# A change to a kernel

A Trainium2 kernel in Tile for eight cores. Each change is traced through the code before it is run; then its result is given, and at the end why.

## The inputs

From the reference program:

~~~python
kernel_name = 'mk_vit_tower_cls_d1_tok_img512_r4_3752cc'
~~~

The reference program's inputs, by name, type and shape, before any split over the cores:

~~~text
x: bfloat16 [64, 2, 104, 104]
cls_tok: bfloat16 [1, 1, 128]
L0_tok_gamma: bfloat16 [10, 104, 104]
L0_tok_beta: bfloat16 [10, 104, 104]
L0_tok_W: bfloat16 [128, 10, 8, 8]
L0_tok_b: bfloat16 [128]
L0_attn_Wq: bfloat16 [64, 128]
L0_attn_Wk: bfloat16 [64, 128]
L0_attn_Wv: bfloat16 [128, 128]
L0_attn_Wgk1: bfloat16 [16, 128]
L0_attn_Wgk2: bfloat16 [64, 16]
L0_attn_bgk2: bfloat16 [64]
L0_attn_gnorm_w: bfloat16 [32]
L0_attn_Wg: bfloat16 [128, 128]
L0_attn_Wo: bfloat16 [128, 128]
L0_ffn_router_w: bfloat16 [128, 8]
L0_ffn_w1: bfloat16 [8, 128, 512]
L0_ffn_b1: bfloat16 [8, 512]
L0_ffn_w2: bfloat16 [8, 512, 128]
L0_ffn_b2: bfloat16 [8, 128]
L0_ffn_gamma: bfloat16 [8, 128]
L0_ffn_beta: bfloat16 [8, 128]
~~~

## The kernel

This version passes the check below.

~~~python
import concourse.bass as bass
from concourse import mybir
from contextlib import ExitStack
BF = mybir.dt.bfloat16
F32 = mybir.dt.float32
U32 = mybir.dt.uint32
AF = mybir.ActivationFunctionType
OP = mybir.AluOpType
AX = mybir.AxisListType
NB = 8
T = 170
CHUNKS = ((0, 1, 2), (4, 5, 6), (3, 7))
NCH = len(CHUNKS)
CM = 3 * T
HC = 85
NPIX = 10 * 104 * 104
ALLAX = ("core_a", "core_b", "hbm")
def input_shard_spec():
    return {"x": (ALLAX, None, None, None)}
def kernel(tc, ins, outs):
    nc = tc.nc
    out = outs[0]
    with ExitStack() as st:
        cpool = st.enter_context(tc.sbuf_pool(name="const", bufs=1))
        wpool = st.enter_context(tc.sbuf_pool(name="work", bufs=2))
        pp = st.enter_context(tc.psum_pool(name="pp", bufs=2))
        def ctile(shape, dt, name):
            return cpool.tile(shape, dt, name=name)
        def ts(o, i, s1, s2, o0, o1=OP.bypass):
            nc.vector.tensor_scalar(o, i, s1, s2, o0, o1)
        ET = mybir.EngineType
        prologue = ExitStack()
        prologue.enter_context(tc.manual_schedule(engines={ET.PE, ET.Activation, ET.DVE, ET.Pool, ET.SP}))
        nc.scalar.preload_act_table_set("natural_log_exp_and_others")
        x = ins["x"]
        xt = ctile([104, 104, 104], BF, "xt")
        nc.vector.memset(xt[0:40, 0, :], 0.0)
        nc.vector.memset(xt[64:104, 103, :], 0.0)
        wtok = ctile([128, 640], BF, "wtok")
        nc.scalar.dma_start(out=wtok[:], in_=ins["L0_tok_W"].rearrange("e c i j -> e (c i j)"))
        gmk = ctile([104, 26, 104], BF, "gmk")
        gam = wpool.tile([104, 26, 104], BF, name="gam", tag="A")
        def dma_gb(eng, t, p0, nm, g):
            eng.dma_start(out=t[p0 + 8 * g:p0 + 8 * g + 8], in_=ins[nm][2 * g:2 * g + 2].rearrange("c (q i) w -> i (c q) w", i=8))
        xfl = x.rearrange("b c h w -> (b c h w)")
        shifts = [(0, 0), (4, -4), (4, 4), (-4, -4), (-4, 4)]
        def dma_x(bh):
            for g, (dr, dw) in enumerate(shifts):
                p0 = 64 * bh + 8 * g
                qa = 1 if (dr < 0 and bh == 0) else 0
                qb = 103 if (dr > 0 and bh == 1) else 104
                base = (bh * 104 + qa) * 832 + dr * 104 + dw
                nc.sync.dma_start(out=xt[p0:p0 + 8, qa:qb, :], in_=xfl[base:base + (qb - qa) * 832].rearrange("(q i w) -> i q w", i=8, w=104))
                wd, ws = max(0, -dw), max(0, dw)
                if qa:
                    nc.sync.dma_start(out=xt[p0 + 4:p0 + 8, 0, wd:wd + 100], in_=x[0, 0, 0:4, ws:ws + 100])
                if qb == 103:
                    nc.sync.dma_start(out=xt[p0:p0 + 4, 103, wd:wd + 100], in_=x[NB - 1, 1, 100:104, ws:ws + 100])
        for g in range(5):
            dma_gb(nc.scalar if g % 2 else nc.sync, gmk, 0, "L0_tok_gamma", g)
        xs = wpool.tile([128, 13, 104], BF, name="xs", tag="hid", bufs=2)
        nc.scalar.dma_start(out=xs[:], in_=x.rearrange("b c (k r) w -> (b c k) r w", r=13))
        dma_x(0)
        for g in range(5):
            dma_gb(nc.sync, gam, 0, "L0_tok_gamma", g)
        for g in range(5):
            dma_gb(nc.sync, gam, 64, "L0_tok_beta", g)
        for g in range(5):
            dma_gb(nc.sync, gmk, 64, "L0_tok_gamma", g)
        dma_x(1)
        ident = ctile([128, 128], BF, "ident")
        nc.gpsimd.memset(ident[:], 0.0)
        nc.gpsimd.affine_select(out=ident[:], in_=ident[:], pattern=[[-1, 128]], compare_op=OP.not_equal, fill=1.0, base=0, channel_multiplier=1)
        pi = ctile([128, 1], U32, "pi")
        nc.gpsimd.iota(pi[:], pattern=[[0, 1]], base=0, channel_multiplier=1)
        wc = wpool.tile([128, 8, 2, 104], BF, name="wc", tag="hid", bufs=2)
        nc.gpsimd.memset(wc[:, :, :, 40:64], 0.0)
        def ldw(name, shape, src, eng=nc.gpsimd):
            t = ctile(shape, BF, name)
            eng.dma_start(out=t[:], in_=src)
            return t
        tokb = ldw("tokb", [128, 1], ins["L0_tok_b"].rearrange("(e a) -> e a", a=1))
        cls = ldw("cls", [128, 1], ins["cls_tok"].rearrange("a b e -> e (a b)"))
        wgk1 = ldw("wgk1", [16, 128], ins["L0_attn_Wgk1"][:, :])
        wgk2 = ldw("wgk2", [64, 16], ins["L0_attn_Wgk2"][:, :])
        wq = ldw("wq", [64, 128], ins["L0_attn_Wq"][:, :])
        wk = ldw("wk", [64, 128], ins["L0_attn_Wk"][:, :])
        wv = ldw("wv", [128, 128], ins["L0_attn_Wv"][:, :])
        wg = ldw("wg", [128, 128], ins["L0_attn_Wg"][:, :])
        wo = ldw("wo", [128, 128], ins["L0_attn_Wo"][:, :])
        bgk = ldw("bgk", [64, 1], ins["L0_attn_bgk2"].rearrange("(e a) -> e a", a=1))
        gnw = ldw("gnw", [32, 1], ins["L0_attn_gnorm_w"].rearrange("(e a) -> e a", a=1))
        oh = ctile([128, NB], F32, "oh")
        nc.gpsimd.memset(oh[:], 1.0)
        nc.gpsimd.affine_select(out=oh[:], in_=oh[:], pattern=[[-16, NB]], compare_op=OP.is_ge, fill=0.0, base=0, channel_multiplier=1)
        nc.gpsimd.affine_select(out=oh[:], in_=oh[:], pattern=[[16, NB]], compare_op=OP.is_ge, fill=0.0, base=15, channel_multiplier=-1)
        onesn = ctile([128, 128], F32, "onesn")
        nc.gpsimd.memset(onesn[:], 1.0 / NPIX)
        cen = ctile([128, 128], BF, "cen")
        nc.gpsimd.memset(cen[:], -1.0 / 128)
        nc.gpsimd.affine_select(out=cen[:], in_=cen[:], pattern=[[-1, 128]], compare_op=OP.not_equal, fill=127.0 / 128, base=0, channel_multiplier=1)
        jm = ctile([128, 128], BF, "jm")
        nc.gpsimd.memset(jm[:], 1.0 / 128)
        padw = {}
        for nm in ("wqT", "wkT", "wgkT"):
            padw[nm] = ctile([128, 4, 32], BF, nm)
            nc.gpsimd.memset(padw[nm][:], 0.0)
        rst = ctile([128, CM], BF, "rst")
        nc.gpsimd.memset(rst[:], 1.0)
        nc.gpsimd.memset(rst[:].rearrange("p (c t) -> p c t", t=HC)[:, :, 0:1], 0.0)
        gbx = ctile([128, 2, 128], BF, "gbx")
        nc.vector.memset(gbx[:].bitcast(U32), 0)
        w2 = ctile([128, 32, 128], BF, "w2")
        w1 = ctile([128, 8, 512], BF, "w1")
        bb = ctile([40, 128], BF, "bb")
        nc.sync.dma_start(out=bb[0:32], in_=ins["L0_ffn_b1"].rearrange("e (k f) -> (e k) f", f=128))
        nc.sync.dma_start(out=bb[32:40], in_=ins["L0_ffn_b2"][:, :])
        w2d = ins["L0_ffn_w2"].rearrange("e (k f) d -> f (e k) d", f=128)
        w1d = ins["L0_ffn_w1"].rearrange("e d f -> d e f")
        for i in range(2):
            nc.sync.dma_start(out=w2[:, 16 * i:16 * i + 16], in_=w2d[:, 16 * i:16 * i + 16])
            nc.sync.dma_start(out=w1[:, 4 * i:4 * i + 4], in_=w1d[:, 4 * i:4 * i + 4])
        rw = ldw("rw", [128, 8], ins["L0_ffn_router_w"][:, :], nc.sync)
        for g in range(4):
            for i_, nm in enumerate(("L0_ffn_gamma", "L0_ffn_beta")):
                nc.sync.dma_start(out=gbx[32 * g:32 * g + 2, i_], in_=ins[nm].rearrange("(k g) d -> k g d", g=4)[:, g])
        eps = {}
        for v in (1e-7, 1e-5, 1e-6):
            eps[v] = ctile([128, 1], F32, "eps%d" % len(eps))
            nc.vector.memset(eps[v][:], v)
        onec = ctile([128, 1], F32, "onec")
        nc.vector.memset(onec[:], 1.0)
        wre = wtok[:].rearrange("e (g c i j) -> e c j g i", g=5, c=2, j=8)
        for c in range(2):
            for o in (0, 64):
                dst = wc[:, :, c, o:o + 40].rearrange("e j (g i) -> e j g i", g=5)
                if c:
                    nc.vector.tensor_copy(dst, wre[:, c])
                else:
                    nc.scalar.copy(dst, wre[:, c])
        gi = ctile([128, 3], U32, "gi")
        ts(gi[:, 0:1], pi[:], 3, 7, OP.logical_shift_right, OP.bitwise_and)
        ts(gi[:, 1:2], pi[:], 7, None, OP.bitwise_and)
        ts(gi[:, 2:3], pi[:], 31, None, OP.bitwise_and)
        gf = ctile([128, 3], F32, "gf")
        nc.vector.tensor_copy(gf[:], gi[:])
        pm = ctile([128, 8], F32, "pm")
        gc, ic = gf[:, 0:1], gf[:, 1:2]
        ts(pm[:, 4:5], gc, 1.0, None, OP.is_equal)
        nc.vector.scalar_tensor_tensor(pm[:, 0:1], gc, 3.0, pm[:, 4:5], OP.is_equal, OP.add)
        ts(pm[:, 5:6], gc, 2.0, None, OP.is_equal)
        nc.vector.scalar_tensor_tensor(pm[:, 1:2], gc, 4.0, pm[:, 5:6], OP.is_equal, OP.add)
        ts(pm[:, 6:7], ic, 4.0, None, OP.is_lt)
        nc.vector.scalar_tensor_tensor(pm[:, 2:3], gc, 3.0, pm[:, 6:7], OP.is_ge, OP.mult)
        nc.vector.tensor_tensor(pm[:, 4:5], pm[:, 4:5], pm[:, 5:6], OP.add)
        nc.vector.scalar_tensor_tensor(pm[:, 3:4], ic, 4.0, pm[:, 4:5], OP.is_ge, OP.mult)
        keep = ctile([128, 4], F32, "keep")
        ts(keep[:], pm[:, 0:4], -1.0, 1.0, OP.mult, OP.add)
        gmv = gmk[:].rearrange("p (c q) w -> p c q w", c=2)
        def edges(o):
            sl_ = slice(o, o + 40)
            for k_, v_ in ((0, gmk[sl_, :, 0:4]), (1, gmk[sl_, :, 100:104]), (2, gmv[sl_, :, 0, :]), (3, gmv[sl_, :, 12, :])):
                ts(v_, v_, keep[(0 if o == 0 else 64):o + 40, k_:k_ + 1], None, OP.mult)
        aw = ctile([128, 13], F32, "aw")
        nc.vector.memset(aw[:], 2.0)
        em = ctile([128, 4], F32, "em")
        ts(em[:, 0:1], ic, 0.0, None, OP.is_equal)
        ts(em[:, 1:2], ic, 7.0, None, OP.is_equal)
        ts(em[:, 2:3], gf[:, 2:3], 0.0, None, OP.is_equal)
        ts(em[:, 3:4], gf[:, 2:3], 1.0, None, OP.is_equal)
        ts(aw[:, 0:4], aw[:, 0:4], em[:, 0:1], None, OP.subtract)
        ts(aw[:, 9:13], aw[:, 9:13], em[:, 1:2], None, OP.subtract)
        edges(0)
        xq = wpool.tile([128, 13, 104], F32, name="xq", tag="z")
        nc.scalar.activation(xq[:], xs[:], AF.Square)
        wT = ctile([104, 8, 2, 128], BF, "wT")
        for half in range(2):
            p = pp.tile([104, 8, 128], BF, name="pwt", tag="a%d" % half)
            for k in range(8):
                nc.tensor.transpose(p[:, k], wc[:, 4 * half + k // 2, k % 2], ident[:])
            dst = wT[:, 4 * half:4 * half + 4].rearrange("p j c e -> p (j c) e")
            if half:
                nc.vector.tensor_copy(dst, p[:])
            else:
                nc.scalar.copy(dst, p[:])
        zt = xt[:].rearrange("p (b r) w -> p b r w", b=4)
        def zmul(eng, bh, bl):
            sl = slice(64 * bh, 64 * bh + 40)
            return eng.tensor_tensor(zt[sl, bl], zt[sl, bl], gmk[sl], OP.mult)
        for bl in range(3):
            zmul(nc.vector, 0, bl)
        R = ctile([128, 2, 13], F32, "R")
        E = ctile([128, 2, 2, 13], F32, "E")
        for s, src in enumerate((xs, xq)):
            nc.vector.tensor_reduce(R[:, s], src[:], AX.X, OP.add)
            for q, o in enumerate((0, 100)):
                nc.vector.tensor_reduce(E[:, q, s], src[:, :, o:o + 4], AX.X, OP.add)
        nc.vector.tensor_tensor(E[:, 0], E[:, 0], E[:, 1], OP.add)
        nc.vector.scalar_tensor_tensor(E[:, 0], R[:], 2.0, E[:, 0], OP.mult, OP.subtract)
        nc.vector.tensor_tensor(E[:, 0], E[:, 0], aw[:].unsqueeze(1).broadcast_to([128, 2, 13]), OP.mult)
        nc.vector.tensor_tensor(R[:], R[:], E[:, 0], OP.add)
        V = ctile([128, 2], F32, "V")
        nc.vector.tensor_reduce(V[:], R[:], AX.X, OP.add)
        Vb = ctile([128, 2, NB], F32, "Vb")
        nc.vector.tensor_tensor(Vb[:], oh[:].unsqueeze(1).broadcast_to([128, 2, NB]), V[:].unsqueeze(2).broadcast_to([128, 2, NB]), OP.mult)
        zv = zt.rearrange("p b (c q) (x j) -> p b c q x j", c=2, j=8)
        def tokens(ch, res):
            imgs = CHUNKS[ch]
            ni = len(imgs)
            pz = res["pz"]
            h = wpool.tile([128, ni, T], BF, name="h", tag="h")
            nc.gpsimd.tensor_copy(h[:, :, 0:1], cls[:].unsqueeze(1).broadcast_to([128, ni, 1]))
            t1 = wpool.tile([128, ni, 169], F32, name="t1", tag="t1", bufs=1)
            for q, b in enumerate(imgs):
                nc.vector.scalar_tensor_tensor(t1[:, q], Gs[:], nmr[:, b:b + 1], Bs[:], OP.mult, OP.add)
            for q, b in enumerate(imgs):
                nc.vector.scalar_tensor_tensor(h[:, q, 1:T], pz[q], trs[:, b:b + 1], t1[:, q], OP.mult, OP.add)
            res["h"] = h
            return h
        def conv(ch, res, tg):
            imgs = CHUNKS[ch]
            if len({b // 4 for b in imgs}) == 1:
                pz = pp.tile([128, len(imgs), 169], F32, name="pz", tag=tg)
                res["pz"] = [pz[:, q] for q in range(len(imgs))]
                order = [(q, j) for q in range(len(imgs)) for j in range(8)]
            else:
                res["pz"] = [pp.tile([128, 169], F32, name="pz%d" % q, tag=tg)[:] for q in range(len(imgs))]
                order = [(q, j) for j in range(8) for q in range(len(imgs))]
            for k, (q, j) in enumerate(order):
                bh, bl = imgs[q] // 4, imgs[q] % 4
                for c in range(2):
                    nc.tensor.matmul(res["pz"][q], lhsT=wT[64 * bh:64 * bh + 40, j, c, :],
                                     rhs=zv[64 * bh:64 * bh + 40, bl, c, :, :, j], start=(j + c == 0), stop=(j + c == 8),
                                     skip_group_check=True)
                if k % 4 == 3:
                    yield
        res = [{} for _ in CHUNKS]
        conv0 = conv(0, res[0], "a0")
        for _ in range(2):
            next(conv0)
        pG = pp.tile([128, 13, 13], F32, name="pG", tag="m", bufs=4)
        pB = pp.tile([128, 13, 13], F32, name="pB", tag="m", bufs=4)
        for j in range(8):
            for c in range(2):
                for p_, o in ((pG, 0), (pB, 64)):
                    gbv = gam[:].rearrange("p (c q) (x j) -> p c q x j", c=2, j=8)
                    nc.tensor.matmul(p_[:], lhsT=wT[o:o + 40, j, c, :], rhs=gbv[o:o + 40, c, :, :, j], start=(j + c == 0), stop=(j + c == 8))
        Gs = ctile([128, 169], F32, "Gs")
        nc.scalar.copy(Gs[:], pG[:].rearrange("p a b -> p (a b)"))
        tokbf = ctile([128, 1], F32, "tokbf")
        nc.scalar.copy(tokbf[:], tokb[:])
        Bs = ctile([128, 169], F32, "Bs")
        nc.scalar.activation(Bs[:], pB[:].rearrange("p a b -> p (a b)"), AF.Identity, bias=tokbf[:])
        for _ in range(3):
            next(conv0)
        pst = pp.tile([128, 2, NB], F32, name="pst", tag="m", bufs=4)
        nc.tensor.matmul(pst[:].rearrange("p s b -> p (s b)"), lhsT=onesn[:], rhs=Vb[:].rearrange("p s b -> p (s b)"), start=True, stop=True)
        for _ in conv0:
            pass
        edges(64)
        zmul(nc.gpsimd, 1, 2)
        mom = ctile([128, 2, NB], F32, "mom")
        nc.vector.tensor_copy(mom[:], pst[:])
        tv = ctile([128, NB], F32, "tv")
        nc.vector.tensor_tensor(tv[:], mom[:, 0], mom[:, 0], OP.mult)
        nc.vector.tensor_tensor(tv[:], mom[:, 1], tv[:], OP.subtract)
        trs = ctile([128, NB], F32, "trs")
        nc.scalar.activation(trs[:], tv[:], AF.Ln, bias=eps[1e-7][:])
        nc.scalar.activation(trs[:], trs[:], AF.Exp, scale=-0.5)
        nmr = ctile([128, NB], F32, "nmr")
        nc.vector.scalar_tensor_tensor(nmr[:], mom[:, 0], -1.0, trs[:], OP.mult, OP.mult)
        def tr(src, rows):
            cols = src.free_size()
            p = pp.tile([128, 128], BF, name="trp", tag="m", bufs=4)
            nc.tensor.transpose(p[:cols, :rows], src, ident[:rows, :rows])
            return p[:cols, :rows]
        def padT(src, name, scale):
            t = padw[name]
            ts(t[:, :, 0:16], tr(src, 64).rearrange("e (h k) -> e h k", h=4), scale, None, OP.mult)
            return t[:].rearrange("e h k -> e (h k)")
        wgk2T = ctile([16, 64], BF, "wgk2T")
        nc.vector.tensor_copy(wgk2T[:], tr(wgk2[:], 64))
        p = pp.tile([128, 64], F32, name="pgk", tag="m", bufs=4)
        nc.tensor.matmul(p[:], lhsT=wgk1[:], rhs=wgk2T[:], start=True, stop=True)
        nc.vector.tensor_copy(padw["wgkT"][:, :, 0:16], p[:].rearrange("e (h k) -> e h k", h=4))
        wgkTf = padw["wgkT"][:].rearrange("e h k -> e (h k)")
        wqT = padT(wq[:], "wqT", 0.25)
        wkT = padT(wk[:], "wkT", 1.0)
        wvT = ctile([128, 128], BF, "wvT")
        nc.scalar.copy(wvT[:], tr(wv[:], 128))
        wgT = ctile([128, 128], BF, "wgT")
        nc.scalar.copy(wgT[:], tr(wg[:], 128))
        selq = ctile([64, 4, 32], BF, "selq")
        nc.vector.memset(selq[:], 0.0)
        nc.vector.tensor_copy(selq[:, :, 0:16], ident[0:64, 0:64].rearrange("e (h k) -> e h k", h=4))
        selv = ctile([32, 4, 32], BF, "selv")
        nc.vector.tensor_copy(selv[:], ident[0:32, 0:32].unsqueeze(1).broadcast_to([32, 4, 32]))
        pvec = pp.tile([128, 2], F32, name="pvec", tag="m", bufs=4)
        nc.tensor.matmul(pvec[:, 0:1], lhsT=selq[:].rearrange("e h k -> e (h k)"), rhs=bgk[:], start=True, stop=True)
        nc.tensor.matmul(pvec[:, 1:2], lhsT=selv[:].rearrange("e h k -> e (h k)"), rhs=gnw[:], start=True, stop=True)
        vec = ctile([128, 2], F32, "vec")
        nc.vector.tensor_copy(vec[:], pvec[:])
        bgkf, gnf = vec[:, 0:1], vec[:, 1:2]
        woT = ctile([128, 128], BF, "woT")
        nc.scalar.mul(woT[:], tr(wo[:], 128), gnf)
        tokens(0, res[0])
        zmul(nc.vector, 1, 0)
        zmul(nc.vector, 1, 1)
        prologue.close()
        mask = ctile([HC, 3, HC], BF, "mask")
        nc.gpsimd.memset(mask[:], 1.0)
        for blk in (0, 2):
            nc.gpsimd.affine_select(out=mask[:, blk], in_=mask[:, blk], pattern=[[1, HC]], compare_op=OP.is_ge, fill=0.0, base=0, channel_multiplier=-1)
        j32 = ctile([128, 128], BF, "j32")
        nc.gpsimd.memset(j32[:], 0.0)
        for h in range(4):
            nc.gpsimd.memset(j32[32 * h:32 * h + 32, 32 * h:32 * h + 32], 1.0 / 32)
        voh = ctile([128, 2, 32], BF, "voh")
        nc.gpsimd.memset(voh[:], 0.0)
        for k in range(2):
            nc.gpsimd.memset(voh[:, k, k:k + 1], 1.0 / 128)
        wv8s = [ctile([HC, 2 * len(im), 4, 32], BF, "wv8_%d" % i) for i, im in enumerate(CHUNKS)]
        for t in wv8s:
            nc.gpsimd.memset(t[:].bitcast(U32), 0)
        mine = [ctile([HC, 2 * len(im), 128], BF, "mine%d" % i) for i, im in enumerate(CHUNKS)]
        every = [ctile([HC, 8, 256 * len(im)], BF, "every%d" % i) for i, im in enumerate(CHUNKS)]
        ffn = {}
        def ffn_weights():
            bm = ctile([40, 1], F32, "bm")
            nc.vector.tensor_reduce(bm[32:40], bb[32:40], AX.X, OP.add)
            ts(bm[32:40], bm[32:40], 1.0 / 128, None, OP.mult)
            ts(bb[32:40], bb[32:40], bm[32:40], None, OP.subtract)
            bT = ctile([128, 40], F32, "bT")
            nc.vector.tensor_copy(bT[:], tr(bb[:], 40))
            yield
            w2m = ctile([128, 32], F32, "w2m")
            w2mb = ctile([128, 32], BF, "w2mb")
            w2c = w2[:].rearrange("p (e k) d -> p e k d", e=8)
            gsel = ctile([128, 2, 128], BF, "gsel")
            for k in range(2):
                ts(gsel[:, k], gbx[:, 0], em[:, 2 + k:3 + k], None, OP.mult)
            ffn.update(w2c=w2c, bT=bT, gsel=gsel)
            yield
            for i in range(4):
                s8 = slice(8 * i, 8 * i + 8)
                hs = wpool.tile([128, 8, 64], BF, name="hs", tag="v")
                nc.vector.tensor_tensor(hs[:], w2[:, s8, 0:64], w2[:, s8, 64:128], OP.add)
                nc.vector.tensor_tensor(hs[:, :, 0:32], hs[:, :, 0:32], hs[:, :, 32:64], OP.add)
                nc.vector.tensor_reduce(w2m[:, s8], hs[:, :, 0:32], AX.X, OP.add)
                ts(w2mb[:, s8], w2m[:, s8], 1.0 / 128, None, OP.mult)
                nc.gpsimd.tensor_tensor(w2[:, s8], w2[:, s8], w2mb[:, s8].unsqueeze(2).broadcast_to([128, 8, 128]), OP.subtract)
                yield
        coll = []
        def attn(ch, res, tg):
            imgs = CHUNKS[ch]
            ni = len(imgs)
            n, nh = ni * T, 2 * ni
            def work(shape, dt, name, bufs=2):
                return wpool.tile(shape, dt, name=name, tag=name, bufs=bufs)
            def ptile(shape, name):
                return pp.tile(shape, F32, name=name, tag=tg)
            def layernorm(src_bf, epsv, dst):
                pc = ptile([128, n], "pc")
                nc.tensor.matmul(pc[:], lhsT=cen[:], rhs=src_bf, start=True, stop=True)
                sq = work([128, n], BF, "sq")
                nc.scalar.activation(sq[:], pc[:], AF.Square)
                yield
                pvv = ptile([128, n], "pvv")
                nc.tensor.matmul(pvv[:], lhsT=jm[:], rhs=sq[:], start=True, stop=True)
                r = work([128, n], F32, "r")
                nc.scalar.activation(r[:], pvv[:], AF.Ln, bias=eps[epsv][:])
                nc.scalar.activation(r[:], r[:], AF.Exp, scale=-0.5)
                nc.vector.tensor_tensor(dst, pc[:], r[:], OP.mult)
                yield
            h = res["h"] if "h" in res else tokens(ch, res)
            hf = h[:].rearrange("p a t -> p (a t)")
            yield
            hn = work([128, n], BF, "hn")
            yield from layernorm(hf, 1e-5, hn[:])
            pk = ptile([128, n], "pk")
            nc.tensor.matmul(pk[:], lhsT=wgkTf, rhs=hn[:], start=True, stop=True)
            a = work([128, n], F32, "ga")
            nc.scalar.activation(a[:], pk[:], AF.Abs, bias=bgkf)
            nc.scalar.activation(a[:], a[:], AF.Exp, scale=-1.0)
            nc.scalar.activation(a[:], a[:], AF.Ln, bias=onec[:])
            m = work([128, n], F32, "gm")
            ts(m[:], pk[:], bgkf, 0.0, OP.add, OP.min)
            yield
            pg = ptile([128, n], "pg")
            nc.tensor.matmul(pg[:], lhsT=wgT[:], rhs=hn[:], start=True, stop=True)
            sg = work([128, n], F32, "sg")
            nc.scalar.activation(sg[:], pg[:], AF.Exp, scale=-1.0)
            ts(sg[:], sg[:], 1e18, None, OP.min)
            nc.vector.tensor_tensor(m[:], m[:], a[:], OP.subtract)
            L = work([128, nh, HC], F32, "L", 1)
            nc.vector.tensor_tensor_scan(L[:].rearrange("p c t -> p (c t)"), rst[:, 0:n], m[:], 0.0, OP.mult, OP.add)
            yield
            D = m[:].rearrange("p (c t) -> p c t", t=HC)
            nc.vector.tensor_tensor(D, L[:], L[:, :, 42:43].broadcast_to([128, nh, HC]), OP.subtract)
            Df = m[:]
            nc.scalar.activation(sg[:], sg[:], AF.Ln, bias=onec[:])
            fx = work([128, ni, 1], F32, "fx")
            Lr = L[:].rearrange("p (b c) t -> p b c t", c=2)
            Dr = D.rearrange("p (b c) t -> p b c t", c=2)
            nc.vector.tensor_tensor(fx[:], Dr[:, :, 0, HC - 1:HC], Lr[:, :, 1, 42:43], OP.add)
            yield
            eq = a
            nc.scalar.activation(eq[:], Df, AF.Exp, scale=1.0 / 16)
            ek = work([128, n], F32, "r")
            nc.scalar.activation(ek[:], Df, AF.Exp, scale=-1.0 / 16)
            nc.scalar.activation(fx[:], fx[:], AF.Exp, scale=1.0 / 16)
            nc.scalar.activation(sg[:], sg[:], AF.Exp, scale=-1.0)
            gs = work([128, n], BF, "gs")
            nc.vector.tensor_tensor(gs[:], pg[:], sg[:], OP.mult)
            yield
            pq = ptile([128, n], "pq")
            nc.tensor.matmul(pq[:], lhsT=wqT, rhs=hn[:], start=True, stop=True)
            qi = work([128, ni, 2, HC], BF, "qi")
            nc.vector.tensor_tensor(qi[:].rearrange("p b c t -> p (b c t)"), pq[:], eq[:], OP.mult)
            pkk = ptile([128, n], "pkk")
            nc.tensor.matmul(pkk[:], lhsT=wkT, rhs=hn[:], start=True, stop=True)
            ki = work([128, ni, 2, HC], BF, "ki")
            nc.vector.tensor_tensor(ki[:].rearrange("p b c t -> p (b c t)"), pkk[:], ek[:], OP.mult)
            kc = work([128, ni, HC], BF, "kc")
            nc.vector.tensor_tensor(kc[:], ki[:, :, 0], fx[:].broadcast_to([128, ni, HC]), OP.mult)
            yield
            v = work([HC, ni, 2, 128], BF, "v")
            vf = v[:].rearrange("p b c d -> p (b c) d")
            for c0 in range(0, nh, 4):
                cn = min(4, nh - c0)
                pv4 = ptile([HC, cn, 128], "pv4")
                for c in range(cn):
                    nc.tensor.matmul(pv4[:, c], lhsT=hn[:, (c0 + c) * HC:(c0 + c + 1) * HC], rhs=wvT[:], start=True, stop=True)
                nc.scalar.copy(vf[:, c0:c0 + cn], pv4[:])
                yield
            A = work([HC, 4 * ni, 3, HC], BF, "A")
            for k, (hd, q0, nq) in enumerate([(hd, q0, min(2, ni - q0)) for hd in range(4) for q0 in range(0, ni, 2)]):
                sl = slice(32 * hd, 32 * hd + 32)
                psc = ptile([HC, nq, 3, HC], "psc")
                for i in range(nq):
                    q = q0 + i
                    for blk, (kt, qt) in enumerate(((ki[sl, q, 0], qi[sl, q, 0]), (kc[sl, q], qi[sl, q, 1]), (ki[sl, q, 1], qi[sl, q, 1]))):
                        nc.tensor.matmul(psc[:, i, blk], lhsT=kt, rhs=qt, start=True, stop=True)
                Ap = A[:, hd * ni + q0:hd * ni + q0 + nq]
                if k % 2:
                    nc.vector.tensor_tensor(Ap, psc[:], mask[:].unsqueeze(1).broadcast_to([HC, nq, 3, HC]), OP.mult)
                else:
                    nc.scalar.copy(Ap, psc[:])
                    for blk in (0, 2):
                        nc.gpsimd.affine_select(out=Ap[:, :, blk], in_=Ap[:, :, blk], pattern=[[0, nq], [1, HC]],
                                                compare_op=OP.is_ge, fill=0.0, base=0, channel_multiplier=-1)
                yield
            po = ptile([128, ni, 2, HC], "po")
            for hd in range(4):
                sl = slice(32 * hd, 32 * hd + 32)
                for q in range(ni):
                    Aq = A[:, hd * ni + q]
                    nc.tensor.matmul(po[sl, q, 0], lhsT=v[:, q, 0, sl], rhs=Aq[:, 0], start=True, stop=True, tile_position=(0, 32 * hd))
                    nc.tensor.matmul(po[sl, q, 1], lhsT=v[:, q, 0, sl], rhs=Aq[:, 1], start=True, stop=False, tile_position=(0, 32 * hd))
                    nc.tensor.matmul(po[sl, q, 1], lhsT=v[:, q, 1, sl], rhs=Aq[:, 2], start=False, stop=True, tile_position=(0, 32 * hd))
            pof = po[:].rearrange("p b c t -> p (b c t)")
            osq = work([128, n], BF, "sq")
            nc.scalar.activation(osq[:], pof, AF.Square)
            yield
            pms = ptile([128, n], "pms")
            nc.tensor.matmul(pms[:], lhsT=j32[:], rhs=osq[:], start=True, stop=True)
            lm = work([128, n], F32, "r")
            nc.scalar.activation(lm[:], pms[:], AF.Ln, bias=eps[1e-5][:])
            rm = work([128, n], BF, "rm")
            nc.scalar.activation(rm[:], lm[:], AF.Exp, scale=-0.5)
            nc.vector.tensor_tensor(gs[:], gs[:], rm[:], OP.mult)
            og = rm
            nc.vector.tensor_tensor(og[:], pof, gs[:], OP.mult)
            yield
            pa = ptile([128, n], "pa")
            nc.tensor.matmul(pa[:], lhsT=woT[:], rhs=og[:], start=True, stop=False)
            nc.tensor.matmul(pa[:], lhsT=ident[:], rhs=hf, start=False, stop=True)
            h2 = work([128, n], BF, "h2")
            nc.scalar.copy(h2[:], pa[:])
            yield
            xf = work([128, n], BF, "xf")
            yield from layernorm(h2[:], 1e-6, xf[:])
            pl = ptile([HC, nh, 8], "pl")
            for c in range(nh):
                nc.tensor.matmul(pl[:, c], lhsT=xf[:, c * HC:(c + 1) * HC], rhs=rw[:], start=True, stop=True)
            lg = work([HC, nh, 8], F32, "lg")
            nc.vector.tensor_copy(lg[:], pl[:])
            mx = work([HC, nh, 8], F32, "mx")
            for c in range(nh):
                nc.vector.max(mx[:, c], lg[:, c])
            ex = work([HC, nh, 8], F32, "ex")
            nc.vector.tensor_tensor(ex[:], lg[:], mx[:, :, 0:1].broadcast_to([HC, nh, 8]), OP.subtract)
            nc.scalar.activation(ex[:], ex[:], AF.Exp)
            nc.vector.tensor_tensor(lg[:], lg[:], mx[:, :, 1:2].broadcast_to([HC, nh, 8]), OP.is_ge)
            nc.vector.tensor_tensor(ex[:], ex[:], lg[:], OP.mult)
            dn = work([HC, nh], F32, "dn")
            nc.vector.tensor_reduce(dn[:], ex[:], AX.X, OP.add)
            nc.vector.reciprocal(dn[:], dn[:])
            wv8 = wv8s[ch]
            nc.vector.tensor_tensor(wv8[:, :, :, 0:2], ex[:].rearrange("p c (k g) -> p c g k", k=2),
                                    dn[:].unsqueeze(2).unsqueeze(3).broadcast_to([HC, nh, 4, 2]), OP.mult)
            pt = pp.tile([128, nh, 86], BF, name="pt", tag=tg)
            for c in range(nh):
                nc.tensor.transpose(pt[:, c, 0:HC], wv8[:, c].rearrange("p g k -> p (g k)"), ident[:HC, :HC])
            wTok = work([128, n], BF, "wTok")
            nc.vector.tensor_copy(wTok[:].rearrange("p (c t) -> p c t", c=nh), pt[:, :, 0:HC])
            res.update(h2=h2, xf=xf, wTok=wTok)
            yield
        def moe_a(ch, res):
            n = len(CHUNKS[ch]) * T
            xf = res["xf"]
            w2c, bT = ffn["w2c"], ffn["bT"]
            def ptile(name):
                return pp.tile([128, n], F32, name=name, tag="m", bufs=4)
            z = wpool.tile([128, 8, n], BF, name="z", tag="z")
            res["z"], res["sq"] = z, []
            def second(e, hid):
                p2 = ptile("p2")
                for f in range(4):
                    nc.tensor.matmul(p2[:], lhsT=w2c[:, e, f], rhs=hid[:, f], start=(f == 0), stop=(f == 3))
                nc.vector.scalar_tensor_tensor(z[:, e], p2[:], bT[:, 32 + e:33 + e], xf[:], OP.add, OP.add)
                sq = wpool.tile([128, n], BF, name="sqe", tag="sqe", bufs=10)
                (nc.vector if ch == NCH - 1 else nc.gpsimd).tensor_tensor(sq[:], z[:, e], z[:, e], OP.mult)
                res["sq"].append(sq)
            prev = None
            for e in range(8):
                hid = wpool.tile([128, 4, n], BF, name="hid", tag="hid", bufs=2)
                for f in range(4):
                    p1 = ptile("p1")
                    nc.tensor.matmul(p1[:], lhsT=w1[:, e, f * 128:(f + 1) * 128], rhs=xf[:], start=True, stop=True)
                    if f != 1 or e % 4 == 3:
                        nc.scalar.activation(hid[:, f], p1[:], AF.Relu, bias=bT[:, 4 * e + f:4 * e + f + 1])
                    else:
                        ts(hid[:, f], p1[:], bT[:, 4 * e + f:4 * e + f + 1], 0.0, OP.add, OP.max)
                    if f % 2:
                        yield
                if prev is not None:
                    second(e - 1, prev)
                    yield
                prev = hid
                if ch == NCH - 1 and e >= 4:
                    if e == 4:
                        early = moe_scale(ch, res, (0,), "a1", "a1")
                    for _ in range(2):
                        next(early, None)
            second(7, prev)
            if ch == NCH - 1:
                for _ in early:
                    pass
            yield
        def moe_scale(ch, res, ks, tg, vtag):
            n = len(CHUNKS[ch]) * T
            last = ch == NCH - 1
            wTok, z, gsel = res["wTok"], res["z"], ffn["gsel"]
            bufs = dict(tag=tg, bufs=4 if tg == "m" else 2)
            pvr = pp.tile([128, n], F32, name="pvr", tag=vtag)
            for k in ks:
                for g in range(4):
                    nc.tensor.matmul(pvr[32 * g:32 * g + 32], lhsT=voh[:, k], rhs=res["sq"][4 * k + g][:],
                                     start=(k == ks[0]), stop=(k == ks[-1]), tile_position=(0, 32 * g))
            r8 = wpool.tile([128, n], F32, name="r8", tag="r8", bufs=1)
            nc.scalar.activation(r8[:], pvr[:], AF.Ln, bias=eps[1e-6][:])
            nc.scalar.activation(r8[:], r8[:], AF.Exp, scale=-0.5)
            wr = wpool.tile([128, n], BF, name="wr", tag="wr", bufs=1)
            nc.vector.tensor_tensor(wr[:], r8[:], wTok[:], OP.mult)
            yield
            prev = None
            for k in ks:
                for g in range(4):
                    e = 4 * k + g
                    pb = pp.tile([128, n], F32, name="pb", **bufs)
                    nc.tensor.matmul(pb[:], lhsT=gsel[32 * g:32 * g + 32, k], rhs=wr[32 * g:32 * g + 32], start=True, stop=True, tile_position=(32 * g, 0))
                    nc.vector.tensor_tensor(z[:, e], pb[:], z[:, e], OP.mult)
                    if last and e == 1:
                        pac = pp.tile([128, n], F32, name="pac", tag="a0")
                        res["pac"] = pac
                        nc.tensor.matmul(pac[:], lhsT=ident[:], rhs=res["h2"][:], start=True, stop=False)
                        nc.tensor.matmul(pac[:], lhsT=gbx[:, 1], rhs=wTok[:], start=False, stop=False)
                    if last and prev is not None:
                        nc.tensor.matmul(res["pac"][:], lhsT=ident[:], rhs=z[:, prev], start=False, stop=False)
                    prev = e
                    yield
            if last:
                nc.tensor.matmul(res["pac"][:], lhsT=ident[:], rhs=z[:, prev], start=False, stop=(prev == 7))
        def moe_b(ch, res):
            imgs = CHUNKS[ch]
            ni = len(imgs)
            n = ni * T
            last = ch == NCH - 1
            h2, wTok, z = res["h2"], res["wTok"], res["z"]
            def ptile(shape, name, dt=F32):
                return pp.tile(shape, dt, name=name, tag="a1")
            yield from moe_scale(ch, res, (1,) if last else (0, 1), "m" if last else "a1", "a1")
            if last:
                pac = res["pac"]
            else:
                pac = ptile([128, n], "pac")
                nc.tensor.matmul(pac[:], lhsT=ident[:], rhs=h2[:], start=True, stop=False)
                nc.tensor.matmul(pac[:], lhsT=gbx[:, 1], rhs=wTok[:], start=False, stop=False)
                for e in range(8):
                    nc.tensor.matmul(pac[:], lhsT=ident[:], rhs=z[:, e], start=False, stop=(e == 7))
            ab = wpool.tile([128, n], BF, name="ab", tag="sq")
            nc.scalar.copy(ab[:], pac[:])
            yield
            av = ab[:].rearrange("p (b t two) -> p b two t", b=ni, two=2)
            pt = ptile([HC, 2 * ni, 128], "ptt", BF)
            for q in range(ni):
                for par in range(2):
                    nc.tensor.transpose(pt[:, 2 * q + par], av[:, q, par], ident[:])
            nc.scalar.copy(mine[ch][:], pt[:])
            if not coll:
                coll.append(st.enter_context(tc.collective(replica_groups=[list(range(8))], shared_outs=[e_[:] for e_ in every], sems=NCH)))
            cc = coll[0]
            cc.remote_dma_broadcast_einops(every[ch][:], mine[ch][:].rearrange("p a d -> p (a d)"), remote_sem=cc.sems[ch], repeat="R p f -> S p R f")
            cc.wait_inc(cc.sems[ch], 16, acquire=[every[ch][:]])
            ov = out.rearrange("(r b) (p a) d -> p r b (a d)", b=NB, a=2)
            ev = every[ch][:].rearrange("p r (q f) -> p r q f", q=ni)
            for q, b in enumerate(imgs):
                (nc.sync, nc.scalar)[q % 2].dma_start(out=ov[:, :, b], in_=ev[:, :, q])
            yield
        def zmuls2():
            for b in CHUNKS[2]:
                zmul(nc.gpsimd, b // 4, b % 4)
            return
            yield
        plan = {
            "c1": (conv(1, res[1], "a1"), (), 0),
            "t0": (attn(0, res[0], "a0"), (), 0),
            "t1": (attn(1, res[1], "a1"), ("c1",), 0),
            "z2": (zmuls2(), ("c1",), 6),
            "fw": (ffn_weights(), ("c1",), 2),
            "A0": (moe_a(0, res[0]), ("t0", "fw"), 0),
            "c2": (conv(2, res[2], "a0"), ("t0", "z2"), 0),
            "t2": (attn(2, res[2], "a0"), ("c2",), 0),
            "B0": (moe_b(0, res[0]), ("A0", "t1"), 4),
            "A1": (moe_a(1, res[1]), ("A0", "t1"), 0),
            "B1": (moe_b(1, res[1]), ("A1", "B0"), 4),
            "A2": (moe_a(2, res[2]), ("A1", "t2"), 0),
            "B2": (moe_b(2, res[2]), ("A2", "B1"), 0),
        }
        done, hold = set(), {k: v[2] for k, v in plan.items()}
        while len(done) < len(plan):
            for k, (g_, need, _) in plan.items():
                if k in done or not all(d in done for d in need):
                    continue
                if hold[k]:
                    hold[k] -= 1
                    continue
                try:
                    next(g_)
                except StopIteration:
                    done.add(k)
~~~

## The check

Each version is built for the chip and then run in the instruction-level simulator with its race detector on. The run must end, and the outputs must be finite and agree with the reference within bounds. A version can fail by a data race, a semaphore race, a deadlock, NaN or inf, wrong values, a read of memory that it has not written, or a refusal by the build. The simulator fills memory that was never written with NaN and refuses most reads of bytes that still belong to an earlier tile. Tile gives a tile its slot at its first write; tiles of one tag take their slots in the order in which the code first writes them, while other ready work may be reordered; a deadlock over slots is found when the kernel is built.

## Change 1, to the kernel above

~~~diff
--- before.py
+++ after.py
@@ -29,8 +29,7 @@
         def ts(o, i, s1, s2, o0, o1=OP.bypass):
             nc.vector.tensor_scalar(o, i, s1, s2, o0, o1)
         ET = mybir.EngineType
-        prologue = ExitStack()
-        prologue.enter_context(tc.manual_schedule(engines={ET.PE, ET.Activation, ET.DVE, ET.Pool, ET.SP}))
+        st.enter_context(tc.manual_schedule(engines={ET.PE, ET.Activation, ET.DVE, ET.Pool, ET.SP}))
         nc.scalar.preload_act_table_set("natural_log_exp_and_others")
         x = ins["x"]
         xt = ctile([104, 104, 104], BF, "xt")
@@ -209,7 +208,7 @@
             ni = len(imgs)
             pz = res["pz"]
             h = wpool.tile([128, ni, T], BF, name="h", tag="h")
-            nc.gpsimd.tensor_copy(h[:, :, 0:1], cls[:].unsqueeze(1).broadcast_to([128, ni, 1]))
+            nc.scalar.copy(h[:, :, 0:1], cls[:].unsqueeze(1).broadcast_to([128, ni, 1]))
             t1 = wpool.tile([128, ni, 169], F32, name="t1", tag="t1", bufs=1)
             for q, b in enumerate(imgs):
                 nc.vector.scalar_tensor_tensor(t1[:, q], Gs[:], nmr[:, b:b + 1], Bs[:], OP.mult, OP.add)
@@ -304,9 +303,6 @@
         woT = ctile([128, 128], BF, "woT")
         nc.scalar.mul(woT[:], tr(wo[:], 128), gnf)
         tokens(0, res[0])
-        zmul(nc.vector, 1, 0)
-        zmul(nc.vector, 1, 1)
-        prologue.close()
         mask = ctile([HC, 3, HC], BF, "mask")
         nc.gpsimd.memset(mask[:], 1.0)
         for blk in (0, 2):
@@ -348,7 +344,7 @@
                 nc.vector.tensor_tensor(hs[:, :, 0:32], hs[:, :, 0:32], hs[:, :, 32:64], OP.add)
                 nc.vector.tensor_reduce(w2m[:, s8], hs[:, :, 0:32], AX.X, OP.add)
                 ts(w2mb[:, s8], w2m[:, s8], 1.0 / 128, None, OP.mult)
-                nc.gpsimd.tensor_tensor(w2[:, s8], w2[:, s8], w2mb[:, s8].unsqueeze(2).broadcast_to([128, 8, 128]), OP.subtract)
+                nc.vector.tensor_tensor(w2[:, s8], w2[:, s8], w2mb[:, s8].unsqueeze(2).broadcast_to([128, 8, 128]), OP.subtract)
                 yield
         coll = []
         def attn(ch, res, tg):
@@ -362,6 +358,7 @@
             def layernorm(src_bf, epsv, dst):
                 pc = ptile([128, n], "pc")
                 nc.tensor.matmul(pc[:], lhsT=cen[:], rhs=src_bf, start=True, stop=True)
+                yield
                 sq = work([128, n], BF, "sq")
                 nc.scalar.activation(sq[:], pc[:], AF.Square)
                 yield
@@ -370,6 +367,7 @@
                 r = work([128, n], F32, "r")
                 nc.scalar.activation(r[:], pvv[:], AF.Ln, bias=eps[epsv][:])
                 nc.scalar.activation(r[:], r[:], AF.Exp, scale=-0.5)
+                yield
                 nc.vector.tensor_tensor(dst, pc[:], r[:], OP.mult)
                 yield
             h = res["h"] if "h" in res else tokens(ch, res)
@@ -389,6 +387,7 @@
             pg = ptile([128, n], "pg")
             nc.tensor.matmul(pg[:], lhsT=wgT[:], rhs=hn[:], start=True, stop=True)
             sg = work([128, n], F32, "sg")
+            yield
             nc.scalar.activation(sg[:], pg[:], AF.Exp, scale=-1.0)
             ts(sg[:], sg[:], 1e18, None, OP.min)
             nc.vector.tensor_tensor(m[:], m[:], a[:], OP.subtract)
@@ -459,6 +458,7 @@
                     nc.tensor.matmul(po[sl, q, 1], lhsT=v[:, q, 0, sl], rhs=Aq[:, 1], start=True, stop=False, tile_position=(0, 32 * hd))
                     nc.tensor.matmul(po[sl, q, 1], lhsT=v[:, q, 1, sl], rhs=Aq[:, 2], start=False, stop=True, tile_position=(0, 32 * hd))
             pof = po[:].rearrange("p b c t -> p (b c t)")
+            yield
             osq = work([128, n], BF, "sq")
             nc.scalar.activation(osq[:], pof, AF.Square)
             yield
@@ -468,6 +468,7 @@
             nc.scalar.activation(lm[:], pms[:], AF.Ln, bias=eps[1e-5][:])
             rm = work([128, n], BF, "rm")
             nc.scalar.activation(rm[:], lm[:], AF.Exp, scale=-0.5)
+            yield
             nc.vector.tensor_tensor(gs[:], gs[:], rm[:], OP.mult)
             og = rm
             nc.vector.tensor_tensor(og[:], pof, gs[:], OP.mult)
@@ -475,6 +476,7 @@
             pa = ptile([128, n], "pa")
             nc.tensor.matmul(pa[:], lhsT=woT[:], rhs=og[:], start=True, stop=False)
             nc.tensor.matmul(pa[:], lhsT=ident[:], rhs=hf, start=False, stop=True)
+            yield
             h2 = work([128, n], BF, "h2")
             nc.scalar.copy(h2[:], pa[:])
             yield
@@ -483,6 +485,7 @@
             pl = ptile([HC, nh, 8], "pl")
             for c in range(nh):
                 nc.tensor.matmul(pl[:, c], lhsT=xf[:, c * HC:(c + 1) * HC], rhs=rw[:], start=True, stop=True)
+            yield
             lg = work([HC, nh, 8], F32, "lg")
             nc.vector.tensor_copy(lg[:], pl[:])
             mx = work([HC, nh, 8], F32, "mx")
@@ -490,7 +493,9 @@
                 nc.vector.max(mx[:, c], lg[:, c])
             ex = work([HC, nh, 8], F32, "ex")
             nc.vector.tensor_tensor(ex[:], lg[:], mx[:, :, 0:1].broadcast_to([HC, nh, 8]), OP.subtract)
+            yield
             nc.scalar.activation(ex[:], ex[:], AF.Exp)
+            yield
             nc.vector.tensor_tensor(lg[:], lg[:], mx[:, :, 1:2].broadcast_to([HC, nh, 8]), OP.is_ge)
             nc.vector.tensor_tensor(ex[:], ex[:], lg[:], OP.mult)
             dn = work([HC, nh], F32, "dn")
@@ -499,9 +504,11 @@
             wv8 = wv8s[ch]
             nc.vector.tensor_tensor(wv8[:, :, :, 0:2], ex[:].rearrange("p c (k g) -> p c g k", k=2),
                                     dn[:].unsqueeze(2).unsqueeze(3).broadcast_to([HC, nh, 4, 2]), OP.mult)
+            yield
             pt = pp.tile([128, nh, 86], BF, name="pt", tag=tg)
             for c in range(nh):
                 nc.tensor.transpose(pt[:, c, 0:HC], wv8[:, c].rearrange("p g k -> p (g k)"), ident[:HC, :HC])
+            yield
             wTok = work([128, n], BF, "wTok")
             nc.vector.tensor_copy(wTok[:].rearrange("p (c t) -> p c t", c=nh), pt[:, :, 0:HC])
             res.update(h2=h2, xf=xf, wTok=wTok)
@@ -520,7 +527,7 @@
                     nc.tensor.matmul(p2[:], lhsT=w2c[:, e, f], rhs=hid[:, f], start=(f == 0), stop=(f == 3))
                 nc.vector.scalar_tensor_tensor(z[:, e], p2[:], bT[:, 32 + e:33 + e], xf[:], OP.add, OP.add)
                 sq = wpool.tile([128, n], BF, name="sqe", tag="sqe", bufs=10)
-                (nc.vector if ch == NCH - 1 else nc.gpsimd).tensor_tensor(sq[:], z[:, e], z[:, e], OP.mult)
+                nc.vector.tensor_tensor(sq[:], z[:, e], z[:, e], OP.mult)
                 res["sq"].append(sq)
             prev = None
             for e in range(8):
@@ -618,23 +625,23 @@
             for q, b in enumerate(imgs):
                 (nc.sync, nc.scalar)[q % 2].dma_start(out=ov[:, :, b], in_=ev[:, :, q])
             yield
-        def zmuls2():
-            for b in CHUNKS[2]:
-                zmul(nc.gpsimd, b // 4, b % 4)
-            return
-            yield
+        def zmuls(b, eng):
+            for b_ in b:
+                zmul(eng, b_ // 4, b_ % 4)
+                yield
         plan = {
-            "c1": (conv(1, res[1], "a1"), (), 0),
+            "z1": (zmuls((4, 5), nc.vector), (), 1),
             "t0": (attn(0, res[0], "a0"), (), 0),
+            "c1": (conv(1, res[1], "a1"), ("z1",), 2),
+            "z2": (zmuls(CHUNKS[2], nc.gpsimd), (), 0),
             "t1": (attn(1, res[1], "a1"), ("c1",), 0),
-            "z2": (zmuls2(), ("c1",), 6),
-            "fw": (ffn_weights(), ("c1",), 2),
+            "fw": (ffn_weights(), ("c1",), 4),
             "A0": (moe_a(0, res[0]), ("t0", "fw"), 0),
             "c2": (conv(2, res[2], "a0"), ("t0", "z2"), 0),
             "t2": (attn(2, res[2], "a0"), ("c2",), 0),
-            "B0": (moe_b(0, res[0]), ("A0", "t1"), 4),
+            "B0": (moe_b(0, res[0]), ("A0", "t1"), 0),
             "A1": (moe_a(1, res[1]), ("A0", "t1"), 0),
-            "B1": (moe_b(1, res[1]), ("A1", "B0"), 4),
+            "B1": (moe_b(1, res[1]), ("A1", "B0"), 0),
             "A2": (moe_a(2, res[2]), ("A1", "t2"), 0),
             "B2": (moe_b(2, res[2]), ("A2", "B1"), 0),
         }
~~~

### Trace

1. The diff, hunk by hunk.
- `manual_schedule` moves from `prologue` to `st`, so it covers the whole kernel on five engines.
- The `cls` copy in `tokens` moves Pool to ACT (SBUF `h`).
- Two `zmul`s and `prologue.close()` leave the prologue.
- The `w2` subtract and the `sqe` square move to DVE.
- `attn` gains ten yields: after `pc`, `r`, `pg`, `po`, `rm`, `pa`, `pl`, the `ex` subtraction and its Exp, `wv8`, `pt`. Two of these lie in `layernorm`, which runs twice.
- `zmuls` replaces `zmuls2`. The plan gains `z1`; `c1`, `fw`, `z2`, `B0` and `B1` change position, needs or holds.

2. Engine legality. `nc.scalar.copy(h[:, :, 0:1], cls...)` reads and writes bf16 SBUF. The two DVE `tensor_tensor`s have both inputs in SBUF from partition 0. All are legal, with `cls`, `w2mb` and `z` written earlier.

3. Are the images each scaled once, before their conv? The prologue does 0, 1, 2 on DVE and 6 on Pool. `z1` does 4 and 5, and `c1` (4, 5, 6) needs `z1`. `z2` does 3 and 7, and `c2` needs `z2`. `edges(64)` is earlier in the prologue. Every `gmk` and `xt` operand has its writer; this closes.

4. With every engine held to written order, a slot wait can no longer be evaded by running later work on that engine. The emission rounds R therefore matter. Plan order is z1, t0, c1, z2, t1, fw, A0, c2, t2, B0, A1, B1, A2, B2.
- `z1`: hold in R1, multiplies in R2 and R3, done R4.
- `c1`: hold in R4 and R5, six yields (24 pairs, every fourth) in R6 to R11, done R12.
- `z2`: R1 and R2, done R3.

5. Yields of `attn(0)`, ni=3: tokens 1; layernorm 2 to 5; `gm` 6; `pg` 7; `L` 8; `fx` 9; `gs` 10; `kc` 11; `pv4` 12 and 13; `A` 14 to 21; `po` 22; `osq` 23; `rm` 24; `og` 25; `pa` 26; `h2` 27; layernorm 28 to 31; `pl` 32; `ex` 33; Exp 34; `wv8` 35; `pt` 36; `wTok` 37. t0 starts in R1 and ends in R38. t1 starts in R12, writes its `h2` in R38 and ends in R49.

6. Does `L`, with one slot, block? t0 writes it in R8 and last reads it in R9; t1 writes it in R19. t2 starts much later. It closes.

7. Tag `v`, two slots: `v(0)` is written in R12 and last read by `po` in R22. `fw` holds through R12 to R15, then emits `hs` in R18 to R21. Each `hs` is consumed within its own step by DVE, so the second slot recycles under free-pool allocation. `v(1)` first appears in R23. Closed.

8. PSUM tags. On `a0`, t0, c2 and t2 run one after another; inside `attn`, `pg` stays live while `pk` is consumed, so `pq` takes `pk`'s bank and `pkk` takes `pg`'s after `gs`. On `a1`, every tile of B1 and of A2's early scale is consumed before its yield. No wait points forward here.

9. Long-lived SBUF tags: `h2 = work([128, n], BF, "h2")` has two slots and three tiles.
- `h2(0)` is written in R27. Its last reader is `nc.tensor.matmul(pac[:], lhsT=ident[:], rhs=h2[:], ...)` in B0.
- `h2(1)` is written in R38. Its last reader is the same line in B1, which needs A1 and B0.
- `h2(2)` is written by t2 and must take `h2(0)`'s slot.
Is B0's `pac` emitted before t2's `h2`?

10. t2's position. `c2` starts in R38, in the round where t0 ends. Its 16 pairs give four yields, R38 to R41, and it is done in R42. t2 starts in R42. With ni=2 it has tokens 1, layernorm 2 to 5, steps 6 to 11, `pv4` 12, `A` 13 to 16, `po` 17, `osq` 18, `rm` 19, `og` 20, `pa` 21, `h2` 22. So `nc.scalar.copy(h2[:], pa[:])` is emitted in R63. Its second `layernorm(h2[:], ...)` emits the `pc` matmul in R64.

11. B0's position. `A0` starts in R38. It has two yields for each of eight experts, seven after `second`, and one at the end: 24 yields, R38 to R61, done R62. B0, hold 0, starts in R62 with `pvr`, `r8` and `wr`. The eight `pb` yields are R63 to R70. `pac` is emitted in R71.

12. Following the wait. In R63 the ACT copy into `h2(2)` finds both slots held, by `h2(0)` and `h2(1)`. It needs the PE matmul of R71 to free `h2(0)`; `h2(1)` is freed later still. On PE, R64's `nc.tensor.matmul(pc[:], lhsT=cen[:], rhs=src_bf...)` reads `h2(2)` and stands before R71's `pac`. The Trainium skill states, in "PSUM — Partial Sum Buffer", that MATMULs start and complete in program order. Thus ACT copy(2) waits for `pac(0)`, `pac(0)` stands behind `pc(2)`, and `pc(2)` waits for copy(2): a closed cycle.

13. Could a count be off enough to open it? The inversion is seven rounds between R64 and R71, and both sides are counted from R38, so t1, `fw` and `z1` do not shift it. Lowering B0's hold from 4 to 0 has already been included. Before the change this region lay outside the manual schedule, so ready `pb` and `pac` work could pass the blocked `pc`.

14. Remaining places. The `sqe` tag with ten slots is served, since B0's `pvr` in R62 is emitted ahead of A1's third square. `z(2)` waits on B0, which is emitted well before A2. Collective semaphores and their order by chunk are untouched.

15. Forecast: operands, image scaling and PSUM tags hold. The `h2` slot cycle is fixed by written order, independent of timings, provided manual scheduling keeps that order per engine. It should be met as a slot deadlock when the kernel is built.

Verdict before the run: it deadlocks (chance of passing: 10 in 100).

### Result

The version deadlocked.

~~~text
concourse.bass_interp.DeadlockException: Deadlock detected!
Tile h2_1378 (needed by I-1379, InstTensorCopy from kernel.py::481) is waiting for a slot of tag 'h2' (without tag= or offset=, a tile's tag is its name) of pool 'work' (bufs=2); all of that tag's slots are held by h2_827, h2_969.
If the tiles on a line above must be live at the same time, raise bufs= for their tag or give some of them another tag.
Core 0, ins I-1385, InstActivation from kernel.py::539 deadlocked waiting for instruction I-1379, InstTensorCopy from kernel.py::481 to start in instruction I-1385
Core 0, ins I-1388, InstActivation from kernel.py::539 deadlocked waiting for instruction I-1385, InstActivation from kernel.py::539 to start in instruction I-1388
Core 0, ins I-1391, InstMatmult from kernel.py::360 deadlocked waiting for instruction I-1379, InstTensorCopy from kernel.py::481 to complete in instruction I-1391
Core 0, ins I-1393, InstMatmult from kernel.py::579 deadlocked waiting for instruction I-1391, InstMatmult from kernel.py::360 to start in instruction I-1393
Core 0, ins I-1394, InstTensorTensor from kernel.py::580 deadlocked waiting for instruction I-1393, InstMatmult from kernel.py::579 to complete in instruction I-1394
Core 0, ins I-1397, InstMatmult from kernel.py::537 deadlocked waiting for instruction I-1393, InstMatmult from kernel.py::579 to start in instruction I-1397
Core 0, ins I-1398, InstActivation from kernel.py::539 deadlocked waiting for instruction I-1397, InstMatmult from kernel.py::537 to complete in instruction I-1398
Core 0, ins I-1398, InstActivation from kernel.py::539 deadlocked waiting for instruction I-1388, InstActivation from kernel.py::539 to start in instruction I-1398
Core 0, ins I-1400, InstMatmult from kernel.py::537 deadlocked waiting for instruction I-1397, InstMatmult from kernel.py::537 to start in instruction I-1400
Core 0, ins I-1401, InstTensorScalarPtr from kernel.py::30 deadlocked waiting for instruct
~~~

## Trying a fix

Steps 9 to 12 found this. `h2_1378` is t2's tile, written by I-1379; the holders `h2_827` and `h2_969` are those of t0 and t1. I-1391 is the blocked `cen` matmul, with I-1393 queued behind it. A third `h2` slot breaks the cycle without delaying t2.

~~~diff
--- before.py
+++ after.py
@@ -478,5 +478,5 @@
             nc.tensor.matmul(pa[:], lhsT=ident[:], rhs=hf, start=False, stop=True)
             yield
-            h2 = work([128, n], BF, "h2")
+            h2 = work([128, n], BF, "h2", 3)
             nc.scalar.copy(h2[:], pa[:])
             yield
~~~

Three slots serve three tiles, so no `h2` copy waits. The extra slot costs about 1 KiB per partition, on a recounted total near 193 KiB of 208. The tightest remaining tag is `wTok`: its third write falls in R73, after B0's `pac` in R71. The third `xf` falls in R67, after A0's last read in R61, and `z` and `sqe` also recycle backwards. The collective under manual scheduling remains the main untested risk. Chance of passing: 84 in 100.

The patched version passed the check.

The run confirms that the third `h2` slot cures the fault, and that the collective under `manual_schedule` passes this check, though not on a chip. It adds no order and gives up only SBUF space. The space total was not confirmed as a figure. "The tightest remaining tag is `wTok`" is false: `wTok` has two rounds to spare, while within one `moe_a` each reuse of a `hid` slot comes one round after `second` last read it.

## Why change 1 failed

Under `manual_schedule` each engine keeps the written order, as the message's "to start" waits show. Neither a slot's last reader nor anything that this reader waits for may therefore stand, on its own engine, behind an instruction that writes or depends on the tile waiting for that slot. The passing kernel also had two `h2` slots, but `prologue.close()` left this part free to be reordered, so `pac` could pass the blocked matmul.

On a chip. The build stops while the instructions are being ordered, so no program exists and nothing reaches a chip.

The trace in hindsight. The forecast was right, and steps 9 to 12 decided it; their rounds recount correctly.

Step 1 is false: "`attn` gains ten yields". The diff adds eleven: two in `layernorm`, then one each after `pg`, `po`, `rm`, `pa`, `pl`, the `ex` subtraction, its Exp, `wv8` and `pt`. The step's own list has eleven entries, and step 5 counts with all of them.

The result settles step 15's open condition, "provided manual scheduling keeps that order per engine". The patched version passed with only the `h2` slots changed, so the rounds of the other tags left no further slot cycle.

To carry over. When a change fixes engine order over generators that are interleaved by a plan, number the rounds and check, for each tag with fewer slots than tiles, that the last reader of the tile whose slot is needed, and everything that this reader waits for, is written before any instruction on the same engine that writes or depends on the new tile.
